# A change to a kernel

A Trainium2 kernel in raw Bass. Each change is traced through the code before it is run; then its result is given, and at the end why.

## The inputs

From the reference program:

~~~python
kernel_name = 'mk_adj_preln_d2_adj_r2_2c888b'
_drawn_inputs = setup_inputs
def setup_inputs(seed: int=0):
    np.random.seed(seed)
    _w = jnp.asarray
    def _rec_inputs():
        import jax
        import jax.numpy as jnp
        _gk = jax.random.key(seed)
        x = -0.001003 + 1 * jax.random.normal(jax.random.fold_in(_gk, 1), (6144, 128), jnp.float32)
        _a = jax.random.bernoulli(jax.random.fold_in(_gk, 2), 0.000325521, (6144, 6144))
        adj = _a.astype(jnp.int32)
        return (x, adj)
    x, adj = _rec_inputs()
    def _L0_gnn_setup():
        import jax, jax.numpy as jnp
        import numpy as np
        M = 6144
        N = 6144
        D = 128
        TEMPERATURE = 0.07
        NEG_PAD = jnp.float32(-2 ** 32 + 1)
        key = jax.random.key(seed)
        k1, k2, k3, k4 = jax.random.split(key, 4)
        xx_anchor = jax.random.normal(k1, (M, D), dtype=jnp.float32)
        inp = jax.random.normal(k2, (N, D), dtype=jnp.float32)
        adj = (jax.random.uniform(k3, (M, N)) < 0.002).astype(jnp.int32)
        limit = jnp.sqrt(6.0 / (D + D)).astype(jnp.float32)
        weight = jax.random.uniform(k4, (D, D), minval=-limit, maxval=limit, dtype=jnp.float32)
        return {'xx_anchor': xx_anchor, 'input': inp, 'adj': adj, 'weight': weight}
    _L0_gnn_all = _L0_gnn_setup()
    _L0_gnn_in = {k: v for k, v in _L0_gnn_all.items() if k in ('input', 'weight')}
    del _L0_gnn_all
    def _L1_gnn_setup():
        import jax, jax.numpy as jnp
        import numpy as np
        N = 4096
        IN = 128
        OUT = 128
        THR = 0.0001
        ALPHA = 0.2
        NEG = -1000000000.0
        key = jax.random.key(seed)
        k1, k2, k3, k4 = jax.random.split(key, 4)
        inp = jax.random.normal(k1, (N, IN), jnp.float32)
        W = jax.random.normal(k2, (IN, OUT), jnp.float32) * (1.414 * np.sqrt(2.0 / (IN + OUT)))
        a = jax.random.normal(k3, (2 * OUT, 1), jnp.float32) * (1.414 * np.sqrt(2.0 / (2 * OUT + 1)))
        adj = jax.random.randint(k4, (N, N), 0, 2, jnp.int32)
        return {'input': inp, 'W': W, 'a': a, 'adj': adj, 'M': N}
    _L1_gnn_all = _L1_gnn_setup()
    _L1_gnn_in = {k: v for k, v in _L1_gnn_all.items() if k in ('W', 'a')}
    del _L1_gnn_all
    return {'x': x, 'adj': adj, 'L0_gnn_input': _L0_gnn_in['input'], 'L0_gnn_weight': _L0_gnn_in['weight'], 'L1_gnn_W': _L1_gnn_in['W'], 'L1_gnn_a': _L1_gnn_in['a']}
def setup_inputs(seed=0):
    import zlib
    import numpy as np
    out = dict(_drawn_inputs(seed))
    spreads = {}
    factors = {}
    for name, (base, spread) in spreads.items():
        noise = np.random.default_rng([zlib.crc32(name.encode()), seed]).standard_normal(out[name].shape)
        drawn = base * np.exp(spread * noise) if base else spread * noise
        out[name] = jnp.asarray(drawn.astype(out[name].dtype))
    for name, factor in factors.items():
        out[name] = (out[name] * factor).astype(out[name].dtype)
    return out
~~~

## The kernel

This version passes the check below. Parts that the changes do not touch are left out, as marked.

~~~python
import concourse.bass as bass
from concourse import mybir
import itertools
from contextlib import ExitStack
F32 = mybir.dt.float32
BF16 = mybir.dt.bfloat16
I32 = mybir.dt.int32
U32 = mybir.dt.uint32
U8 = mybir.dt.uint8
F8 = mybir.dt.float8e4
ALU = mybir.AluOpType
ACT = mybir.ActivationFunctionType
# ... lines 13 to 22 left out
class Chain:
# ... lines 24 to 29 left out
    def step(self):
        self.n += 1
        self.eng.sem_inc(self.sem, 1)
        self.eng.wait_ge(self.sem, self.n)
    def reset(self):
        self.eng.sem_clear(self.sem)
        self.n = 0
# ... lines 37 to 44 left out
def dense_path(nc, x, adj, inp, w0, w1, a, out):
# ... lines 46 to 54 left out
    with ExitStack() as ctx:
# ... lines 56 to 159 left out
        def attention(layer):
# ... lines 161 to 170 left out
            with nc.Block() as block:
# ... lines 172 to 187 left out
                def _(dve):
                    link = Chain(dve, chain)
                    with dve.Fori(0, T) as t:
# ... lines 191 to 201 left out
                        for c in range(NC):
                            cs = slice(c * C, (c + 1) * C)
                            if layer == 0:
                                dve.wait_ge(score_r, t * NC + (c + 1))
                                link.step()
# ... lines 207 to 247 left out
                        link.reset()
# ... lines 249 to 311 left out
        with nc.Block() as block:
            @block.vector
            def _(dve):
                link = Chain(dve, chain)
                with dve.Fori(0, T) as t:
# ... lines 317 to 321 left out
                    link.reset()
# ... lines 323 to 358 left out
def fast_path(nc, x, adj, inp, w0, w1, a, out, overflow):
# ... lines 360 to 362 left out
    SIZES = [B] * (T // B)
    PART = 16
    INP_AT = [8, 12, 16]
    NB = len(SIZES)
    FROM = [sum(SIZES[:b]) for b in range(NB)]
# ... lines 368 to 397 left out
    def rows_of(tensor, b, start=0):
        t0, size = FROM[b] - start, SIZES[b]
        return tensor[t0 * P:(t0 + size) * P, :].rearrange("(p j) d -> p j d", j=size)
    def table_of(b):
        g = FROM[b] * P // THIRD
        return rows_of(tables[g], b, g * THIRD // P)
    def last_of(g):
        return max(b for b in range(NB) if FROM[b] * P < (g + 1) * THIRD)
    ctx = ExitStack()
    with ctx:
# ... lines 408 to 532 left out
        ws_kept, mean_kept, inp_summed, no_row_r, RT_r = (sem(s) for s in (
            "ws_kept", "mean_kept", "inp_summed", "no_row_r", "RT_r"))
# ... lines 535 to 538 left out
        spread_r, spread_used = sem("spread_r"), sem("spread_used")
# ... lines 540 to 542 left out
        hid_r, hid_turned, hid_kept, h_r, h_kept, rec_r = (sem(s) for s in (
            "hid_r", "hid_turned", "hid_kept", "h_r", "h_kept", "rec_r"))
# ... lines 545 to 553 left out
        def tiles(b):
            return bass.ds(FROM[b], SIZES[b])
        def edges(b):
            return bass.ds(FROM[b] * G, SIZES[b] * G)
        def wait(eng, s, value):
            if value > 0:
                eng.wait_ge(s, value)
# ... lines 561 to 592 left out
        RPARTS = [sum((SIZES[k] * G + 3) // 4 for k in range(b)) for b in range(NB + 1)]
        def parts_of(b):
            return RPARTS[b + 1] - RPARTS[b]
# ... lines 596 to 598 left out
        def halves(j):
            return [b for b in range(NB) if FROM[b] // B == j]
# ... lines 601 to 606 left out
        with nc.Block() as block:
            @block.sync
            def _(sp):
                def store(b):
                    sp.wait_ge(rec_r, b + 1)
                    sp.dma_start(table_of(b), hs[:, b % 2, 0:SIZES[b], :]).then_inc(table_stored[b % 2], 16)
                for n in range(NB):
                    for u in range(SIZES[n]):
                        for third in range(G):
                            load = (FROM[n] + u) * G + third
                            wait(sp, signed, load - RING + 1)
# ... lines 618 to 640 left out
                def own(j):
                    for b in halves(j):
                        at = FROM[b] - j * B
# ... lines 644 to 655 left out
            def _(pool):
# ... lines 657 to 700 left out
                link.reset()
                def neighbours(b, first, last):
                    pool.wait_ge(idx_r, b + 1)
                    if b < NB - 1:
                        wait(pool, att_r, b - 1)
                    for e in range(first, last):
                        at = FROM[b] * G + e
# ... lines 708 to 752 left out
                records(0, FROM[NB - 1], T)
# ... lines 754 to 756 left out
            def _(act):
                link = Chain(act, act_chain)
                act.wait_ge(key_const, 1)
                def convert(n, c):
                    load = FROM[n] * G + c
                    act.wait_ge(adj_loaded[load % RING], (load // RING + 1) * 16)
                    wait(act, folded, load - SIGNS + 1)
                    nc.scalar.activation(sign[:, load % SIGNS, :], ring[:, load % RING, :], ACT.Sign, bias=half_c[:],
                                         scale=1.0, saturate=False).then_inc(signed, 1)
                def hidden_x(b):
                    act.wait_ge(ln_x_r, (FROM[b] + SIZES[b] - 1) // PART + 1)
                    wait(act, hx_turned, b)
                    for t in range(SIZES[b]):
                        tile = FROM[b] + t
                        last = nc.scalar.activation(hx[:, t, :], x_all[:, tile, :], ACT.Relu,
                                                    bias=shift_x[:, tile:tile + 1], scale=rstd_x[:, tile:tile + 1])
                    last.then_inc(hx_r, 1)
                def keep_turned_x(b):
                    act.wait_ge(hx_turned, b + 1)
                    wait(act, g_made, b)
                    nc.scalar.copy(hx_t[:, 0:SIZES[b]], cols(W0, b)).then_inc(hx_kept, 1)
                def keep_high(b):
                    act.wait_ge(g_made, b + 1)
                    wait(act, spread_r, FROM[b])
                    nc.scalar.copy(g3[:, 0, 0:SIZES[b]], cols(W0, b)).then_inc(g_high, 1)
                def keep_R(b):
                    for i in range(0, SIZES[b] * G, 4):
                        width = min(4, SIZES[b] * G - i)
                        act.wait_ge(R_made, RPARTS[b] + i // 4 + 1)
                        nc.scalar.copy(R_all[:, bass.ds(FROM[b] * G + i, width), :],
                                       one_hot_bank(i // 4)[:, 0:width * P].rearrange("p (e r) -> p e r", r=P),
                                       saturate=False).then_inc(R_r, 1)
                def keep_RT(b):
                    for i in range(0, SIZES[b] * G, 4):
                        width = min(4, SIZES[b] * G - i)
                        act.wait_ge(RT_made, RPARTS[b] + i // 4 + 1)
                        nc.scalar.copy(RT_all[:, bass.ds(FROM[b] * G + i, width), :],
                                       one_hot_bank(parts_of(b) + i // 4)[:, 0:width * P].rearrange("p (e r) -> p e r", r=P),
                                       saturate=False).then_inc(RT_r, 1)
                def keep_h(b):
                    act.wait_ge(h_r, b + 1)
                    wait(act, table_stored[b % 2], 16 * (b // 2))
                    nc.scalar.copy(hs[:, b % 2, 0:SIZES[b], 0:D], cols(W1, b)).then_inc(h_kept, 1)
                def exponent(b):
                    act.wait_ge(centred, b + 1)
                    nc.scalar.activation(ex[:, 0:SIZES[b]], sc[:, 0:SIZES[b]], ACT.Exp, bias=zero_c[:],
                                         scale=1.0 / TEMPERATURE).then_inc(ex_r, 1)
                def exponent_of_edges(b):
                    act.wait_ge(d_r, b + 1)
                    nc.scalar.activation(x_e[:, 0:SIZES[b] * G], d_e[:, 0:SIZES[b] * G], ACT.Exp, bias=zero_c[:],
                                         scale=1.0 / TEMPERATURE).then_inc(exp_e_r, 1)
                def hidden(b):
                    act.wait_ge(ln_r, b + 1)
                    wait(act, hid_turned, b)
                    for t in range(SIZES[b]):
                        last = nc.scalar.activation(hid[:, t, :], x_all[:, FROM[b] + t, :], ACT.Relu,
                                                    bias=shift[:, t:t + 1], scale=rstd[:, t:t + 1])
                    last.then_inc(hid_r, 1)
                def keep_turned(b):
# ... lines 816 to 827 stand in the diff
                    if 0 <= b4 < NB:
                        hidden(b4)
                    more(2)
                    if 0 <= b3 < NB:
                        exponent_of_edges(b3)
                    if 0 <= b4 < NB:
                        keep_turned(b4)
                    more(1)
                    if 0 <= b1 < NB:
                        hidden_x(b1)
                    if 0 <= b4 < NB:
                        keep_h(b4)
                    if 0 <= b2 < NB:
                        keep_high(b2)
                    more(6)
                    if 0 <= b1 < NB:
                        keep_R(b1)
                    more(1)
                    if 0 <= b1 < NB:
                        keep_RT(b1)
                        keep_turned_x(b1)
                    more(1)
                    if n == 0:
                        act.wait_ge(wt_r, 1)
                        nc.scalar.copy(w1_t[:], W0[:, 0:P]).then_inc(wt_kept, 1)
                        act.wait_ge(ws_r, 1)
                        nc.scalar.copy(w1_s[:], W0[:, P:P + 3]).then_inc(ws_kept, 1)
                    if n == 1:
                        act.wait_ge(mean_r, 1)
                        nc.scalar.mul(mean_b[:], W1[:, 0:D], 1.0 / N).then_inc(mean_kept, 1)
                def elu_parts(j):
                    wait(act, out_r, j - 1)
                    act.wait_ge(att2_r, j + 1)
                    nc.scalar.activation(zr[j % 2], quads(att2[j % 4]), ACT.Relu, bias=zero_c[:], scale=-1.0).then_inc(neg_r, 1)
                    act.wait_ge(neg_r, j + 1)
                    nc.scalar.activation(zr[j % 2], zr[j % 2], ACT.Exp, bias=zero_c[:], scale=-1.0).then_inc(e_r, 1)
                def scale_last_edges(i):
                    act.wait_ge(w_act_r, i + 1)
                    wait(act, att2_r, 2 * i)
                    for e in range(BG - BY_ACT, BG):
                        last = nc.scalar.activation(RTp2[1][:, e, :], RT_all[:, (2 * i + 1) * BG + e, :], ACT.Copy,
                                                    scale=w_act[:, e - BG + BY_ACT:e - BG + BY_ACT + 1])
                    last.then_inc(scaled_r, 1)
                def exponent2(i):
                    act.wait_ge(cen2, i + 1)
                    nc.scalar.activation(ex2, sc2, ACT.Exp, bias=zero_c[:], scale=1.0).then_inc(ex2_r, 1)
                def exponent2_of_edges(i):
# ... lines 875 to 888 left out
            def _(dve):
# ... lines 890 to 898 left out
                def find(b, u):
                    tile = FROM[b] + u
# ... lines 901 to 905 left out
                def decode(b):
                    q, size = b % 2, SIZES[b]
                    w = size * NKEY
                    dve.wait_ge(keys_used, FROM[b] + size)
# ... lines 910 to 921 left out
                def list_columns(b):
# ... lines 923 to 939 left out
                def spread_lists(b):
                    q, size = b % 2, SIZES[b]
                    ts(pen_all[:, tiles(b), :], above[:, 0, 0:size], -1.0, FAR, ALU.add, ALU.mult)
                    tt(over_list[:, 0:size], over_list[:, 0:size], lists[:, 0:size, SLOTS - 1], ALU.max)
                    ts(empty_all[:, tiles(b)], cum[:, 0, 0:size], 0.0, None, ALU.is_equal)
                    per_third = lists[:, 0:size].unsqueeze(2).broadcast_to([P, size, G, SLOTS])
                    link(copy(lists3[:, q, 0:size, :, 0:SLOTS], per_third))
                    link(tt(lists3[:, q, 0:size, :, SLOTS:2 * SLOTS], per_third, lists3[:, q, 0:size, :, 0:SLOTS],
                            ALU.subtract))
                def ends_of_rows(b):
                    q, size = b % 2, SIZES[b]
                    n_e = size * G
                    dve.wait_ge(pref_r, b + 1)
                    tt(below[:, 0:n_e], iota_b[:].unsqueeze(1).broadcast_to([P, n_e, P]),
                       SA[:, BG:BG + n_e].unsqueeze(2).broadcast_to([P, n_e, P]), ALU.is_lt).then_inc(below_r, 1)
                    tt(lists3[:, q, 0:size, :, 2 * SLOTS].rearrange("p b g -> p g b"),
                       SA[:, 0:n_e].rearrange("p (b g) -> p g b", g=G), cum[:, 1:G + 1, 0:size], ALU.subtract)
                    tt(over_end[:, 0:n_e], over_end[:, 0:n_e], SA[:, BG:BG + n_e], ALU.max).then_inc(lists3_r, 1)
                def columns_of_edges(b):
# ... lines 959 to 976 left out
                def record(b):
# ... lines 978 to 989 left out
                    tt(pieces[:, :, 2 * D + 2], dst_w[:, 0:size], pieces[:, :, 2 * D + 1], ALU.subtract).then_inc(rec_r, 1)
                def score(b):
                    n_e = SIZES[b] * G
                    dve.wait_ge(X_r[b], n_e * 16)
                    for t in range(SIZES[b]):
                        dve.wait_ge(spread_r, FROM[b] + t + 1)
                        for e in range(t * G, (t + 1) * G):
                            g = e - t * G
                            prod = spread_bank(t)[:, g * P:(g + 1) * P]
                            last = stt(prod, prod, 1.0, x_of(b)[:, e, :], ALU.mult, ALU.mult,
                                       accum_out=s_e[:, b % 2, e:e + 1])
                        last.then_inc(spread_used, 1)
                def pieces_of_scores(b):
                    n_e = SIZES[b] * G
                    s, parts = s_e[:, b % 2, 0:n_e], s3[:, 0:n_e]
                    dve.wait_ge(spread_used, FROM[b] + SIZES[b])
                    link(copy(parts[:, :, 0], s))
                    link(tt(s_w[:, 0:n_e], s, parts[:, :, 0], ALU.subtract))
                    link(copy(parts[:, :, 1], s_w[:, 0:n_e]))
                    link(tt(parts[:, :, 2], s_w[:, 0:n_e], parts[:, :, 1], ALU.subtract))
                    tt(pick3[:, 0:n_e], ohs_all[:, edges(b), :].unsqueeze(2).broadcast_to([P, n_e, PIECES, SLOTS]),
                       parts.unsqueeze(3).broadcast_to([P, n_e, PIECES, SLOTS]), ALU.mult).then_inc(so_r, 1)
                def split_g(b):
                    size = SIZES[b]
                    dve.wait_ge(g_high, b + 1)
                    link(tt(g_r[:, 0:size], cols(W0, b), g3[:, 0, 0:size], ALU.subtract))
                    link(copy(g3[:, 1, 0:size], g_r[:, 0:size]))
                    tt(g3[:, 2, 0:size], g_r[:, 0:size], g3[:, 1, 0:size], ALU.subtract).then_inc(g3_r, 1)
                def centre(b):
                    size = SIZES[b]
                    score_, top = sc[:, 0:size], mi[:, 0:size, 0]
                    dve.wait_ge(rows_r, b + 1)
                    link(nc.vector.reduce_sum(score_, SB[:, 0:size * RW].rearrange("p (b c s) -> p b s c", b=size, c=PIECES), AX))
                    link(tt(score_, score_, pen_all[:, tiles(b), :], ALU.add))
                    link(nc.vector.reduce_max(top, score_, AX))
                    tt(score_, score_, mi[:, 0:size, 0:1].broadcast_to([P, size, SLOTS]), ALU.subtract).then_inc(centred, 1)
                def normalise(b):
                    size = SIZES[b]
                    parts = mi3[:, 0:size]
                    dve.wait_ge(ex_r, b + 1)
                    link(nc.vector.reduce_sum(sm[:, 0:size], ex[:, 0:size], AX))
                    link(nc.vector.reciprocal(mi[:, 0:size, 1], sm[:, 0:size]))
                    link(copy(parts[:, :, 0, :], mi[:, 0:size]))
                    link(tt(mi_w[:, 0:size], mi[:, 0:size], parts[:, :, 0, :], ALU.subtract))
                    link(copy(parts[:, :, 1, :], mi_w[:, 0:size]))
                    tt(parts[:, :, 2, :], mi_w[:, 0:size], parts[:, :, 1, :], ALU.subtract).then_inc(p_r, 1)
                def differences(b):
                    n_e = SIZES[b] * G
                    dve.wait_ge(pe_r, b + 1)
                    link(nc.vector.reduce_sum(
                        mie[:, 0:n_e], SB[:, B * RW:B * RW + n_e * 2 * PIECES].rearrange("p (e c k) -> p e k c", c=PIECES, k=2),
                        AX))
                    tt(d_e[:, 0:n_e], s_e[:, b % 2, 0:n_e], mie[:, 0:n_e, 0], ALU.subtract).then_inc(d_r, 1)
                def shares(b):
                    n_e = SIZES[b] * G
                    dve.wait_ge(exp_e_r, b + 1)
                    link(tt(p_e[:, 0:n_e], x_e[:, 0:n_e], mie[:, 0:n_e, 1], ALU.mult))
                    wait(dve, att_r, b)
                    tt(RTp[:, 0:n_e], RT_all[:, edges(b), :], p_e[:, 0:n_e].unsqueeze(2).broadcast_to([P, n_e, P]), ALU.mult
                       ).then_inc(RTp_r, 1)
                def rsqrt_of(rstd_, var_, half_, newton_):
                    link(ts(rstd_.bitcast(I32), var_.bitcast(I32), -0.5, RSQRT_SEED, ALU.mult, ALU.add))
                    for _ in range(3):
                        link(tt(newton_, rstd_, rstd_, ALU.mult))
                        link(tt(newton_, newton_, half_, ALU.mult))
                        link(stt(rstd_, newton_, 1.5, rstd_, ALU.add, ALU.mult))
                def norms_of_x(k):
                    part = bass.ds(k * PART, PART)
                    for t in range(PART):
                        last = nc.vector.bn_stats(stats[:, t, :], x_all[:, k * PART + t, :])
                    link(last)
                    for t in range(PART):
                        last = nc.vector.bn_aggr(mv_x[:, t, :], stats[:, t, :])
                    link(last)
                    ts(var_x[:], mv_x[:, :, 1], EPS, None, ALU.add)
                    link(ts(half_x[:], mv_x[:, :, 1], EPS, -0.5, ALU.add, ALU.mult))
                    rsqrt_of(rstd_x[:, part], var_x[:], half_x[:], newton_x[:])
                    stt(shift_x[:, part], mv_x[:, :, 0], -1.0, rstd_x[:, part], ALU.mult, ALU.mult).then_inc(ln_x_r, 1)
                def rows_without_edges(b):
                    wait(dve, att_r, b)
                    for t in range(SIZES[b]):
                        last = ts(no_row[:, t, :], ident[:], empty_all[:, FROM[b] + t:FROM[b] + t + 1], None, ALU.mult)
                    last.then_inc(no_row_r, 1)
                def add_attention(b):
                    dve.wait_ge(hx_r, b + 1)
                    dve.wait_ge(att_r, b + 1)
                    link(tt(x_all[:, tiles(b), :], x_all[:, tiles(b), :], cols(att_of(b), b), ALU.add))
                    for t in range(SIZES[b]):
                        last = nc.vector.bn_stats(stats[:, t, :], x_all[:, FROM[b] + t, :])
                    link(last)
                    for t in range(SIZES[b]):
                        last = nc.vector.bn_aggr(mv[:, t, :], stats[:, t, :])
                    link(last)
                def norms(b):
                    ts(var[:], mv[:, :, 1], EPS, None, ALU.add)
                    link(ts(half_var[:], mv[:, :, 1], EPS, -0.5, ALU.add, ALU.mult))
# ... lines 1086 to 1095 stand in the diff
                        shares(b3)
                    if 0 <= b1 < NB:
                        list_columns(b1)
                    if 0 <= b4 < NB:
                        record(b4)
                    if 0 <= b1 < NB:
                        spread_lists(b1)
                    if 0 <= b2 < NB:
                        split_g(b2)
                    if 0 <= b1 < NB:
                        ends_of_rows(b1)
                    if 0 <= b2 < NB:
                        score(b2)
                    if n < NB:
                        find(n, 0)
                    if 0 <= b2 < NB:
                        pieces_of_scores(b2)
                    if n < NB:
                        find(n, 1)
                    if n == 0:
                        dve.wait_ge(x_loaded, 48)
                        norms_of_x(0)
                    if 0 <= b1 < NB:
                        columns_of_edges(b1)
                    if 0 <= b3 < NB:
                        add_attention(b3)
                    if 0 <= b2 < NB:
                        centre(b2)
                    if 0 <= b3 < NB:
                        norms(b3)
                    if n < NB:
                        find(n, 2)
                    if n < 2:
                        norms_of_x(n + 1)
                    if 0 <= b2 < NB:
                        normalise(b2)
                    if n < NB:
                        find(n, 3)
                    if 0 <= b2 < NB:
                        rows_without_edges(b2)
                        differences(b2)
                    link.step()
                    link.reset()
                nc.vector.reduce_max(over[:, 0:1], over_rest[:], AX)
                nc.vector.reduce_max(over[:, 1:2], over_key[:], AX)
                nc.vector.reduce_max(over[:, 2:3], over_list[:], AX)
# ... lines 1142 to 1195 left out
                def weights2(i):
# ... lines 1197 to 1201 left out
                    wait(dve, scaled_r, i)
                    link(tt(w_act[:], w_e[:, own:], spread_shares(i)[:, own:, PK - 1], ALU.mult))
                    dve.sem_inc(w_act_r, 1)
                def shares2(j):
                    wait(dve, att2_r, j - 1)
                    w = shares_of(j // 2)[:, (j % 2) * BG:(j % 2 + 1) * BG]
                    n_e = BG if j % 2 == 0 else BG - BY_ACT
                    tt(RTp2[j % 2][:, 0:n_e], RT_all[:, bass.ds(j * BG, n_e), :],
                       w[:, 0:n_e].unsqueeze(2).broadcast_to([P, n_e, P]), ALU.mult).then_inc(RTp2_r, 1)
                def result(j):
                    dve.wait_ge(neg_r, j + 1)
                    link(stt(x_all[:, rows4(j), :], quads(att2[j % 4]), 0.0, x_all[:, rows4(j), :], ALU.max, ALU.add))
                    dve.wait_ge(e_r, j + 1)
                    stt(x_all[:, rows4(j), :], zr[j % 2], -1.0, x_all[:, rows4(j), :], ALU.add, ALU.add).then_inc(out_r, 1)
                pieces_of_own()
                for i in range(NQ + 2):
                    e1, e2 = 0 <= i - 1 < NQ, 0 <= i - 2
                    if i < NQ:
                        take(i)
                    if e1:
                        differences2(i - 1)
                    if e2:
                        result(2 * (i - 2))
                    if e1:
                        weights2(i - 1)
                        shares2(2 * (i - 1))
                    if i < NQ:
                        centre2(i)
                    if e1:
                        shares2(2 * (i - 1) + 1)
                    if i < NQ:
                        norm2(i)
                    if e2:
                        result(2 * (i - 2) + 1)
                link.step()
                link.reset()
            @block.tensor
            def _(pe):
                mm, tr = nc.tensor.matmul, nc.tensor.transpose
                pe.wait_ge(key_const, 1)
                def fold(n, c):
                    tile, third = FROM[n] + c // G, c % G
                    load = tile * G + third
                    if third == 0:
                        wait(pe, keys_used, tile - 1)
                    pe.wait_ge(signed, load + 1)
                    bank_ = K[tile % 2]
                    if third == 0:
                        mm(bank_[:], key_one[:], key_add[:], start=True, stop=False)
                    for j in range(TB):
                        last = mm(bank_[:], bits[:, third * TB + j, :], sign[:, load % SIGNS, j * FOLD:(j + 1) * FOLD],
                                  start=False, stop=(third == G - 1 and j == TB - 1))
                    last.then_inc(folded, 1)
# ... lines 1255 to 1261 stand in the diff
                            last = mm(spread_bank(t)[:, g * P:(g + 1) * P], R_all[:, (FROM[b] + t) * G + g, :],
                                      g3[:, c, t, :], start=(c == 0), stop=(c == PIECES - 1))
                    last.then_inc(spread_r, 1)
# ... lines 1265 to 1278 stand in the diff
                            pe.wait_ge(R_r, RPARTS[b] + i // 4 - 1)
                        mm(one_hot_bank(i // 4)[:, 0:width * P], step_of[:],
                           below[:, i:i + width].rearrange("p e r -> p (e r)"), start=True, stop=True).then_inc(R_made, 1)
                def make_RT(b):
                    n = parts_of(b)
                    for k in range(n):
                        width = min(4, SIZES[b] * G - 4 * k)
                        if n + k - 2 < n:
                            pe.wait_ge(R_r, RPARTS[b] + n + k - 1)
                        else:
                            pe.wait_ge(RT_r, RPARTS[b] + k - 1)
                        for e in range(4 * k, 4 * k + width):
                            last = mm(one_hot_bank(n + k)[:, (e - 4 * k) * P:(e - 4 * k + 1) * P], below[:, e, :], step_of[:],
                                      start=True, stop=True)
                        last.then_inc(RT_made, 1)
# ... lines 1294 to 1299 stand in the diff
                            last = mm(SA[:, e * LW:(e + 1) * LW], R_all[:, FROM[b] * G + e, :],
                                      lists3[:, b % 2, t, g, 0:LW], start=True, stop=True)
                    last.then_inc(lists_r, 1)
                def rows(b):
                    pe.wait_ge(so_r, b + 1)
                    pe.wait_ge(RT_r, RPARTS[b + 1])
                    for t in range(SIZES[b]):
                        for g in range(G):
                            e = t * G + g
                            last = mm(SB[:, t * RW:(t + 1) * RW], RT_all[:, FROM[b] * G + e, :],
                                      pick3[:, e].rearrange("p c s -> p (c s)"), start=(g == 0), stop=(g == G - 1))
                    last.then_inc(rows_r, 1)
                def edge_shares(b):
                    pe.wait_ge(p_r, b + 1)
                    for t in range(SIZES[b]):
                        for g in range(G):
                            e = t * G + g
                            at = B * RW + e * 2 * PIECES
                            last = mm(SB[:, at:at + 2 * PIECES], R_all[:, FROM[b] * G + e, :],
                                      mi3[:, t].rearrange("p c k -> p (c k)"), start=True, stop=True)
                    last.then_inc(pe_r, 1)
                def attend(b):
                    pe.wait_ge(no_row_r, b + 1)
                    pe.wait_ge(RTp_r, b + 1)
                    if att_of(b) is W1:
                        wait(pe, h_kept, b)
                    for t in range(SIZES[b]):
                        for g in range(G):
                            e = t * G + g
                            mm(att_of(b)[:, t * D:(t + 1) * D], RTp[:, e, :], x_of(b)[:, e, :],
                               start=(g == 0), stop=False)
                        last = mm(att_of(b)[:, t * D:(t + 1) * D], no_row[:, t, :], mean_b[:], start=False, stop=True)
                    last.then_inc(att_r, 1)
                def turn_hx(b):
                    pe.wait_ge(hx_r, b + 1)
                    wait(pe, g3_r, b)
                    wait(pe, spread_used, FROM[b])
                    for t in range(SIZES[b]):
                        last = tr(W0[:, t * P:(t + 1) * P], hx[:, t, :], ident[:])
                    last.then_inc(hx_turned, 1)
                def project_hx(b):
                    pe.wait_ge(hx_kept, b + 1)
                    for t in range(SIZES[b]):
                        last = mm(W0[:, t * D:(t + 1) * D], hx_t[:, t, :], w_sb[:, 0, :], start=True, stop=True)
                    last.then_inc(g_made, 1)
                def turn_hid(b):
                    pe.wait_ge(hid_r, b + 1)
                    wait(pe, h_kept, b)
                    for t in range(SIZES[b]):
                        last = tr(W1[:, t * P:(t + 1) * P], hid[:, t, :], ident[:])
                    last.then_inc(hid_turned, 1)
                def project_hid(b):
                    pe.wait_ge(hid_kept, b + 1)
                    pe.wait_ge(lists_kept, min(b + 3, NB))
                    wait(pe, rec_r, b)
                    for t in range(SIZES[b]):
# ... lines 1356 to 1367 stand in the diff
                    if 0 <= b2 < NB:
                        project_hx(b2)
                    if 0 <= b4 < NB:
                        turn_hid(b4)
                    more(1)
                    if 0 <= b4 < NB:
                        project_hid(b4)
                    more(2)
                    if 0 <= b3 < NB:
                        if b3 == 0:
                            pe.wait_ge(mean_kept, 1)
                        attend(b3)
                    if 0 <= b1 < NB:
                        first_edges(b1)
                    more(1)
                    if 0 <= b2 < NB:
                        spread(b2, 0)
                    more(1)
                    if 0 <= b2 < NB:
                        spread(b2, 1)
                        spread(b2, 2)
                        spread(b2, 3)
                    more(1)
                    if 0 <= b1 < NB:
                        make_R(b1)
                        turn_hx(b1)
                        edges_lists(b1)
                    if 0 <= b2 < NB:
                        rows(b2)
                    if 0 <= b1 < NB:
                        make_RT(b1)
                    more(5)
                    if n == 0:
                        pe.wait_ge(pool_const, 1)
                        pe.wait_ge(w_loaded, 48)
                        tr(W0[:, 0:P], w_sb[:, 1, :], ident[:]).then_inc(wt_r, 1)
                        pe.wait_ge(wt_kept, 1)
                        mm(W0[:, P:P + 3], w1_t[:], a_sb[:], start=True, stop=True).then_inc(ws_r, 1)
                        pe.wait_ge(ws_kept, 1)
                    if n == 1:
                        pe.wait_ge(inp_summed, 1)
                        mm(W1[:, 0:D], ones[:], inp_sum[:], start=True, stop=True).then_inc(mean_r, 1)
                pe.wait_ge(over_r, 1)
                mm(SB[0:1, 511:512], over1[:], ones[:, 0:1], start=True, stop=True).then_inc(over_sum, 1)
                def rows2(i):
                    pe.wait_ge(src_r, 1)
                    wait(pe, cen2, i - 1)
# ... lines 1415 to 1433 left out
                def attend2(j):
# ... lines 1435 to 1437 left out
                    wait(pe, out_r, j - 3)
# ... lines 1439 to 1476 left out
~~~

## The check

Each version is built for the chip and then run in the instruction-level simulator with its race detector on. The run must end, and the outputs must be finite and agree with the reference within bounds. A version can fail by a data race, a semaphore race, a deadlock, NaN or inf, wrong values, a read of memory that it has not written, or a refusal by the build. The simulator fills memory that was never written with NaN and refuses most reads of bytes that still belong to an earlier tile.

## Change 1, to the kernel above

~~~diff
--- before.py
+++ after.py
@@ -816,12 +816,26 @@
                     act.wait_ge(hid_turned, b + 1)
                     wait(act, h_r, b)
                     nc.scalar.copy(hid_t[:, 0:SIZES[b]], cols(W1, b)).then_inc(hid_kept, 1)
+                def drain(b2, b3, b4):
+                    if b4 < NB:
+                        hidden(b4)
+                        keep_turned(b4)
+                    if b2 < NB:
+                        keep_high(b2)
+                    if b4 < NB:
+                        keep_h(b4)
+                    if b3 < NB:
+                        exponent(b3)
+                        exponent_of_edges(b3)
                 for n in range(NB + 5):
                     b1, b2, b3, b4 = n - 1, n - 2, n - 3, n - 4
                     loads = iter(range(SIZES[n] * G if n < NB else 0))
                     def more(count):
                         for c in itertools.islice(loads, count):
                             convert(n, c)
+                    if n > NB:
+                        drain(b2, b3, b4)
+                        continue
                     if 0 <= b3 < NB:
                         exponent(b3)
                     more(1)
@@ -1086,10 +1100,39 @@
                     wait(dve, hid_r, b)
                     rsqrt_of(rstd[:], var[:], half_var[:], newton[:])
                     stt(shift[:], mv[:, :, 0], -1.0, rstd[:], ALU.mult, ALU.mult).then_inc(ln_r, 1)
+                def drain(b1, b2, b3, b4):
+                    if b1 < NB:
+                        decode(b1)
+                        list_columns(b1)
+                        spread_lists(b1)
+                        ends_of_rows(b1)
+                    if b3 < NB:
+                        shares(b3)
+                    if b4 < NB:
+                        record(b4)
+                    if b2 < NB:
+                        split_g(b2)
+                    if b1 < NB:
+                        columns_of_edges(b1)
+                    if b3 < NB:
+                        add_attention(b3)
+                        norms(b3)
+                    if b2 < NB:
+                        score(b2)
+                        pieces_of_scores(b2)
+                        rows_without_edges(b2)
+                        centre(b2)
+                        normalise(b2)
+                        differences(b2)
                 for n in range(NB + 5):
                     b1, b2, b3, b4 = n - 1, n - 2, n - 3, n - 4
                     if n == 1:
                         dve.wait_ge(pool_const, 1)
+                    if n >= NB:
+                        drain(b1, b2, b3, b4)
+                        link.step()
+                        link.reset()
+                        continue
                     if 0 <= b1 < NB:
                         decode(b1)
                     if 0 <= b3 < NB:
@@ -1255,7 +1298,7 @@
                 def spread(b, t):
                     pe.wait_ge(g3_r, b + 1)
                     pe.wait_ge(R_r, RPARTS[b + 1])
-                    pe.wait_ge(RT_r, RPARTS[b + 1])
+                    pe.wait_ge(RT_r, RPARTS[min(b + 2, NB)] if b >= NB - 2 else RPARTS[b + 1])
                     wait(pe, spread_used, FROM[b] + t // 3)
                     for g in range(G):
                         for c in range(PIECES):
@@ -1265,14 +1308,14 @@
                 def first_edges(b):
                     pe.wait_ge(deg_r, b + 1)
                     wait(pe, lists_kept, b)
-                    wait(pe, rec_r, b - 2)
+                    wait(pe, rec_r, b - 3 if b == NB - 1 else b - 2)
                     n_e = SIZES[b] * G
                     rhs = deg[:, 0:SIZES[b]].rearrange("p b g -> p (b g)")
                     mm(SA[:, 0:n_e], tri_lt[:], rhs, start=True, stop=True)
                     mm(SA[:, BG:BG + n_e], tri_le[:], rhs, start=True, stop=True).then_inc(pref_r, 1)
                 def make_R(b):
                     pe.wait_ge(below_r, b + 1)
-                    wait(pe, spread_used, FROM[b])
+                    wait(pe, spread_used, FROM[NB - 2] if b == NB - 1 else FROM[b])
                     for i in range(0, SIZES[b] * G, 4):
                         width = min(4, SIZES[b] * G - i)
                         if i // 4 >= 2:
@@ -1294,6 +1337,7 @@
                 def edges_lists(b):
                     pe.wait_ge(R_r, RPARTS[b + 1])
                     pe.wait_ge(lists3_r, b + 1)
+                    wait(pe, rec_r, b - 2)
                     for t in range(SIZES[b]):
                         for g in range(G):
                             e = t * G + g
@@ -1356,12 +1400,37 @@
                         mm(W1[:, t * D:(t + 1) * D], hid_t[:, t, :], w_sb[:, 1, :], start=True, stop=True)
                         last = mm(small_of(b)[:, 3 * t:3 * t + 3], hid_t[:, t, :], w1_s[:], start=True, stop=True)
                     last.then_inc(h_r, 1)
+                def drain(b1, b2, b3, b4):
+                    if b2 < NB:
+                        project_hx(b2)
+                    if b4 < NB:
+                        turn_hid(b4)
+                        project_hid(b4)
+                    if b3 < NB:
+                        edge_shares(b3)
+                    if b1 < NB:
+                        first_edges(b1)
+                        make_R(b1)
+                        edges_lists(b1)
+                        make_RT(b1)
+                    if b3 < NB:
+                        attend(b3)
+                    if b2 < NB:
+                        for t in range(SIZES[b2]):
+                            spread(b2, t)
+                    if b1 < NB:
+                        turn_hx(b1)
+                    if b2 < NB:
+                        rows(b2)
                 for n in range(NB + 5):
                     b1, b2, b3, b4 = n - 1, n - 2, n - 3, n - 4
                     loads = iter(range(SIZES[n] * G if n < NB else 0))
                     def more(count):
                         for c in itertools.islice(loads, count):
                             fold(n, c)
+                    if n >= NB:
+                        drain(b1, b2, b3, b4)
+                        continue
                     if 0 <= b3 < NB:
                         edge_shares(b3)
                     more(1)
~~~

### Trace

1. Hunks in order.
- ScalarE: `drain(b2, b3, b4)` for n > NB, with the order hidden, keep_turned, keep_high, keep_h, exponent, exponent_of_edges.
- VectorE: `drain` for n >= NB, then `link.step()` and `link.reset()`.
- `spread`: the RT_r wait rises to `RPARTS[NB]` for b >= NB-2.
- `first_edges`: the rec_r wait drops to b-3 for b = NB-1 (SA).
- `make_R`: the spread_used wait drops to `FROM[NB-2]` for b = NB-1 (one_hot_bank).
- `edges_lists`: a new wait rec_r >= b-2 (SA).
- TensorE: `drain` for n >= NB.

2. Numbers. T = 6144/128 = 48. The calls `find(n, 0..3)` give B = 4, so NB = 12 and FROM[b] = 4b. With G = 3 (`third`), RPARTS[b] = 3b. No new instruction, operand or allocation appears, and every call keeps its trip. Counts therefore end where they did, and only order and wait values need tracing.

3. Trip 12 (b1=11, b2=10, b3=9, b4=8): can it finish?
- TensorE: project_hx(10), turn_hid(8), project_hid(8), edge_shares(9), first_edges(11), make_R(11), edges_lists(11), make_RT(11), attend(9), spread(10,·), turn_hx(11), rows(10).
- ScalarE, old order: exponent(9), hidden(8), exponent_of_edges(9), keep_turned(8), hidden_x(11), keep_h(8), keep_high(10), keep_R(11), keep_RT(11), keep_turned_x(11).
- In the old order edge_shares(b3) opens the TensorE trip, yet differences(b2) closes the previous VectorE trip and waits for `pe_r >= b+1`. So differences(9) ends VectorE trip 11 and needs edge_shares(9) from TensorE trip 12.
- The drain puts turn_hid(8) and project_hid(8) ahead of edge_shares(9). These need hidden(8) and keep_turned(8).

4. Does ScalarE reach keep_turned(8)?
- exponent(9) needs centred >= 10. centre(9) is in VectorE trip 11, before differences(9), so it passes.
- hidden(8) needs ln_r >= 9, from norms(8) in trip 11, so it passes.
- `exponent_of_edges(9)` has `act.wait_ge(d_r, b + 1)`, which means d_r >= 10. Only the last line of differences(9) raises d_r to 10.
- In the unchanged loop `keep_turned(b4)` follows `exponent_of_edges(b3)`.
- The ScalarE test is `if n > NB`, so at n = 12 it is false and the old order runs. keep_turned(8) is stuck behind d_r >= 10.

5. The dependence of exponent(9) in step 4 needs a recheck against the trip numbers.
- normalise(9) in VectorE trip 11 waits for ex_r >= 10, which comes from exponent(9) in ScalarE trip 12, its first call.
- centre(9) needs rows_r >= 10, from rows(9) in TensorE trip 11.
- The printed context gives ScalarE `if 0 <= b3 < NB: exponent(b3)` with b3 = n-3 = 9 at n = 12, which is consistent.
- p_r reaches 10 after normalise(9), so `pe.wait_ge(p_r, b + 1)` in edge_shares(9) could be met if TensorE got that far.

6. Does TensorE get that far?
- project_hx(10) needs hx_kept >= 11, from keep_turned_x(10) at the end of ScalarE trip 11. That call waits for hx_turned >= 11 (turn_hx(10), TensorE trip 11) and g_made >= 10, so it passes.
- turn_hid(8) needs hid_r >= 9 (hidden(8), issued before the stall) and h_kept >= 8 (keep_h(7), trip 11), so it passes.
- project_hid(8) opens with `pe.wait_ge(hid_kept, b + 1)`, which means hid_kept >= 9.
- The only increment printed is `nc.scalar.copy(hid_t[:, 0:SIZES[b]], cols(W1, b)).then_inc(hid_kept, 1)` in keep_turned. After keep_turned(0..7) the count is 8, and the ninth increment is keep_turned(8).

7. The chain put together:
- TensorE in project_hid(8) waits for hid_kept >= 9.
- That needs keep_turned(8), which is behind exponent_of_edges(9) on ScalarE, waiting for d_r >= 10.
- That needs differences(9), whose `dve.wait_ge(pe_r, b + 1)` waits for pe_r >= 10.
- That needs edge_shares(9), which the drain issues after project_hid(8) on TensorE.
- pe_r stands at 9 after edge_shares(0..8). All three waits block their own streams, so the cycle closes on every schedule.
- In the old order edge_shares(9) came first on TensorE and broke the cycle.

8. A second cycle lies on the same line. project_hid(8) also waits for `lists_kept >= min(b + 3, NB)` = 11. The incrementing line is left out, so it is not used here. Its `rec_r >= 8` is met by record(7) in VectorE trip 11.

9. Is any changed line met before the stall?
- Trips 0 to 11 keep their order on all three engines.
- The changed values in `spread` apply to b = 10 and 11, which are b2 in trips 12 and 13. In the drain they lie after project_hid(8). For b = 9 in trip 11 the expression gives `RPARTS[b + 1]` = 30, as before.
- `first_edges` and `make_R` change only for b = 11, which is trip 12, after the stall. For b = 10 in trip 11 the waits are rec_r >= 8 and spread_used >= 40, unchanged.
- The new wait in `edges_lists(b)`, rec_r >= b-2, repeats the value that first_edges(b) already waited for earlier in the same trip for b <= 10. For b <= 2 the `wait` helper emits nothing. It can add no block.

10. Do the three instructions reached in trip 12 race?
- project_hx(10) writes W0 after hx_kept >= 11, the completion of ScalarE's read of the transposed W0. It used to follow edge_shares(9), which waits for p_r >= 10.
- VectorE's earlier W0 read, split_g(9), is covered by `wait(pe, g3_r, b)` = 10 in turn_hx(10). That function also waits for spread_used >= 40, which covers score(9). W0 is free.
- turn_hid(8) writes W1 after h_kept >= 8. The other W1 user is attend(8) when `att_of(b) is W1`, read by add_attention(8). hidden(8) waits for ln_r >= 9 from norms(8), which follows add_attention(8) and its linked read on VectorE, and turn_hid(8) waits for hid_r >= 9. The read is complete before the transpose.
- record(7) may read W1 and its lines are left out. It precedes add_attention(8) and norms(8) in VectorE trip 11, and the linked steps between them lead to ln_r = 9, so the same chain covers it.

11. Later places, briefly.
- make_R(11) with spread_used >= 40 and spread(10) with RT_r >= 36 swap the use of the shared banks, and make_RT(11) precedes spread(10) in the drain, which fits those values.
- The definitions of `one_hot_bank` and `spread_bank` are left out.
- None of this code is reached once the stall in step 7 holds.

12. Weighing. The cycle in step 7 rests on printed lines only: the hid_kept wait, the ScalarE test `n > NB`, the d_r wait and the pe_r wait. It holds on every schedule, at TensorE trip 12. The accesses before it close in steps 9 and 10, and any fault in later drain trips comes after it. The forecast is a deadlock, with TensorE at hid_kept >= 9, ScalarE at d_r >= 10 and VectorE at pe_r >= 10.

Verdict before the run: it deadlocks (chance of passing: 3 in 100).

### Result

The version deadlocked.

~~~text
DeadlockException: Deadlock detected!
simulate(): machine quiescent with 8 timeline(s) still parked — deadlock:
  Core 0: DVE waits for PE, PE waits for ACT, ACT waits for DVE.
  The program has branches, so an instruction said to be still to come may never run.
  Core 0: DVE is stuck at I-4804 (TensorReduce, kernel.py:1053): pe_r (Sem155) is 9 and must be >= 10. PE I-8136 (Matmult, kernel.py:1362) would add 1, but comes 20 instructions after I-8115, where PE is stuck; 2 more instructions would add to it.
  Core 0: PE is stuck at I-8115 (EventSemaphore, just before kernel.py:1400): hid_kept (Sem164) is 8 and must be >= 9. ACT I-2240 (TensorCopy, kernel.py:818) would add 1, but comes 2 instructions after I-2237, where ACT is stuck; 3 more instructions would add to it.
  Core 0: ACT is stuck at I-2237 (Activation, kernel.py:806): d_r (Sem156) is 9 and must be >= 10. DVE I-4806 (TensorTensor, kernel.py:1056) would add 1, but comes 1 instruction after I-4804, where DVE is stuck; 2 more instructions would add to it.
  Core 0: SP is stuck at I-361 (DMACopy, kernel.py:612): rec_r (Sem167) is 8 and must be >= 9. DVE I-4884 (TensorTensor, kernel.py:1004) would add 1, but comes 54 instructions after I-4804, where DVE is stuck; 3 more instructions would add to it.
  Core 0: PL is stuck at I-1116 (RegisterMove, just before kernel.py:708): idx_r (Sem135) is 11 and must be >= 12. DVE I-4905 (TensorScalarPtr, kernel.py:988) would add 1, but comes 66 instructions after I-4804, where DVE is stuck.
~~~

## Trying a fix

Step 7 found this cycle, and the message shows it: `pe_r` 9 of 10, `hid_kept` 8 of 9, `d_r` 9 of 10. TensorE must issue edge_shares(9) first at n = NB only, because ScalarE drains from n = 13 and there needs turn_hid before exponent.

~~~diff
--- before.py
+++ after.py
@@ -1402,4 +1402,6 @@
                     last.then_inc(h_r, 1)
                 def drain(b1, b2, b3, b4):
+                    if b1 < NB:
+                        edge_shares(b3)
                     if b2 < NB:
                         project_hx(b2)
@@ -1407,5 +1409,5 @@
                         turn_hid(b4)
                         project_hid(b4)
-                    if b3 < NB:
+                    if b3 < NB <= b1:
                         edge_shares(b3)
                     if b1 < NB:
~~~

At trip 12 edge_shares(9) needs only normalise(9), so `d_r` reaches 10 and keep_turned(8) follows. At trip 13 turn_hid(9) and project_hid(9) free ScalarE for exponent(10) before edge_shares(10) waits for `p_r`. Each call is still issued once. The remaining risk is the lowered `rec_r` wait in first_edges(11), which depends on the left-out place of `small_of` in PSUM, and other bank reuse in the drain. Chance of passing: 77 in 100.

The patched version passed the check.

The run confirms the patch as a whole; the patched version was not run on a chip. It cures the cycle and keeps every `drain`. In trip 12 it gives up the change's late place for `edge_shares(9)`, so `project_hx(10)` and `turn_hid(8)` now follow its `p_r` wait. The cause's "must issue edge_shares(9) first" is too strict: any place ahead of `project_hid(8)` breaks the cycle. No run tested the lowered `rec_r` wait alone.

## Why change 1 failed

The deciding rule comes from the code: a wait blocks its own stream, so an increment queued behind it cannot arrive if the wait itself depends on that increment. The same waits stand in the passing kernel, where `edge_shares(b3)` opens the TensorE trip and breaks the cycle. A chip would hang too (not run): the Trainium skill, Debugging Trainium Hangs, lists unsatisfiable semaphore waits as a cause of hangs.

The trace in hindsight. Step 7 decided it, built on steps 3, 4 and 6. Step 8's "A second cycle" is false: it shows one more wait, lists_kept >= 11, and no cycle. Steps 1 and 9 overstate the change in `spread`: the RT_r wait rises only for b = 10 (33 to 36), and for b = 11 it is `RPARTS[12]` = 36 before and after. Step 2's "No new instruction" overlooks the new rec_r wait in `edges_lists`. Step 10's "three instructions reached" is wrong: in trip 12 TensorE issues the matmuls and transposes of two calls, project_hx(10) and turn_hid(8), and stops at the first wait of the third, project_hid(8). Steps 2 (B, G), 8, 10 (`record`, `att_of`, `link`) and 11 (`one_hot_bank`, `spread_bank`) rested on left-out lines. SP's "3 more instructions" after rec_r 9 fits NB = 12. The patched version keeps the bank waits of step 11, and the detector reports no race there.

To carry over. When a change reorders trips of a hand-synchronised pipeline, trace the trip where new and old order meet, above all where the engines switch order at different trips (`n >= NB` against `n > NB`). For each call moved later, find who waits on its increment, including the end of another engine's previous trip, and check whether a call now ahead of it depends on that waiter.
